# A change to a kernel

A Trainium2 kernel in Tile for eight cores. Each change is traced through the code before it is run; then its result is given, and at the end why.

## The inputs

From the reference program:

~~~python
kernel_name = 'mk_flamingo_gated_d1_seqx_r4_d8269b'
~~~

The reference program's inputs, by name, type and shape, before any split over the cores:

~~~text
x: bfloat16 [16, 256, 256]
ctx_1024: bfloat16 [16, 77, 256]
g_xattn: bfloat16 [1]
g_ffn: bfloat16 [1]
L0_xattn_ln_lat_w: bfloat16 [256]
L0_xattn_ln_lat_b: bfloat16 [256]
L0_xattn_ln_media_w: bfloat16 [256]
L0_xattn_ln_media_b: bfloat16 [256]
L0_xattn_Wq: bfloat16 [256, 512]
L0_xattn_Wkv: bfloat16 [256, 1024]
L0_xattn_Wo: bfloat16 [512, 256]
L0_ffn_W_fc: bfloat16 [1024, 256]
L0_ffn_b_fc: bfloat16 [1024]
L0_ffn_A_fc: bfloat16 [16, 256]
L0_ffn_B_fc: bfloat16 [1024, 16]
L0_ffn_W_proj: bfloat16 [256, 1024]
L0_ffn_b_proj: bfloat16 [256]
L0_ffn_A_proj: bfloat16 [16, 1024]
L0_ffn_B_proj: bfloat16 [256, 16]
~~~

## The kernel

This version passes the check below.

~~~python
from contextlib import ExitStack
from concourse import mybir
from concourse.libnrt import PhysicalAddress, get_dma_mask_from_physical, logical_to_physical_core_id
from concourse.masks import make_identity
F32 = mybir.dt.float32
F16 = mybir.dt.float16
BF16 = mybir.dt.bfloat16
ALU = mybir.AluOpType
AF = mybir.ActivationFunctionType
AX = mybir.AxisListType
ET = mybir.EngineType
EPS = 1e-5
MAGIC = 1536.0
ORDER = """
sx.0.0:V oa:G ag.0.0:V sx.0.1:V vv.0.0:V ag.0.1:V vv.0.1:V sc.0:V agc.0:V vvc.0:V px.0.0:G px.0.1:G xh.0.0:V
tx.0.0:P54 pc.0:G lnf:V xh.0.1:V hl:G sc.1:V ch.0:V tx.0.1:P ex.0.1:A4 tc.0:P3 agc.1:V ex.0.0:V5 ec.0.0:A3 ec.0.1:A3
qp.0.3:P5 qp.0.2:P4 vvc.1:V sx.1.0:V qp.0.1:P2 kp.0.0:P3 qm:V ag.1.0:V kp.0.1:P1 sx.1.1:V kc.0.1:P1 vv.1.0:V
kc.0.0:P3 kp.0.2:P0 pc.1:G eq.0.2:A4 eq.0.1:A2 kc.0.2:P0 eq.0.3:A5 ch.1:G ag.1.1:V px.1.0:G vv.1.1:V ek.0.2:A0 qb:G
ek.0.1:V1 xh.1.0:V kp.0.3:P5 kc.0.3:P5 ek.0.0:A3 tc.1:P4 px.1.1:G am.0.0.1:P1 ec.1.0:V4 ek.0.3:A5 xh.1.1:G
am.0.0.2:P0 qp.0.0:P2 ec.1.1:A4 vp.0.0:P3 tx.1.0:P54 mx.0.0.2:V0 tx.1.1:P eq.0.0:A2 vp.0.1:P2 mx.0.0.1:V1 ex.1.0:A5
qy:G ex.1.1:V4 ev.0.0:A3 am.0.0.3:P0 ev.0.1:A2 qa:V am.0.0.0:P1 kp.1.0:P5 kc.1.0:P5 ek.1.0:A5 qp.1.3:P4 qp.1.2:P3
eq.1.2:A3 kp.1.3:P2 mx.0.0.3:V0 mx.0.0.0:V1 qt:P5 qn:V5 sp.0.0:V am.0.1.0:P0 am.0.1.1:P1 kc.1.3:P2 mx.0.1.0:V0
sq.0.0:V qp.1.0:P5 eq.1.3:A4 qp.1.1:P4 kp.1.1:P3 ek.1.3:A2 eq.1.1:A4 sel:G eq.1.0:A5 fm.0.0:P2 kc.1.1:P3 am.1.1.3:P0
en.0.0:A2 kp.1.2:P4 kc.1.2:P4 ob:G ek.1.1:A3 qd:V ek.1.2:A4 mx.0.1.1:V1 qe:P5 mx.1.1.3:V0 tg:A am.0.1.3:P1
bs.0.0.2:P32 qs:V5 xp.0.0.2.1:A2 am.0.1.2:P0 mx.0.1.3:V1 bs.0.0.0:P54 xp.0.0.2.0:A3 am.1.0.2:P1 vp.1.2:P2 vp.0.2:P3
qi:V mx.0.1.2:V0 qj:V xp.0.0.0.0:A5 xp.0.0.0.1:A4 mx.1.0.2:V1 am.1.0.3:P0 ev.1.2:A2 ev.0.2:A3 bs.0.0.1:P54 qf:V
am.1.0.0:P1 sp.0.1:V sq.0.1:V fm.0.1:P2 xp.0.0.1.0:A5 en.0.1:A2 vp.1.1:P3 mx.1.0.3:V0 am.1.1.0:P0 mx.1.0.0:V1
bs.0.1.2:P52 xp.0.0.1.1:A4 ev.1.1:A3 am.1.0.1:P1 qq.0:V bs.0.1.0:P43 xp.0.1.2.0:A5 mx.1.1.0:V0 am.1.1.2:P0
xp.0.1.2.1:A2 pv.0.0.1:P5 mx.1.0.1:V1 bs.0.1.1:P21 mx.1.1.2:V0 xp.0.1.0.1:A3 am.1.1.1:P0 sp.1.0:V xp.0.1.0.0:A4
rc.0.0.1:V5 qq.1:G sq.1.0:V om.0.0.1:V5 mx.1.1.1:V0 xp.0.1.1.0:A2 vp.1.0:P4 fm.1.0:P5 xp.0.1.1.1:A1 pv.0.0.0:P3
qu:P2 rc.0.0.0:V3 en.1.0:A5 ev.1.0:A4 pv.0.1.1:P1 om.0.0.0:V3 pv.0.1.0:P5 qv.1:V2 fo.0.0:P4 qv.0:V2 rc.0.1.1:V1
sp.1.1:V om.0.1.1:V1 bs.1.0.0:P32 bpt:G rc.0.1.0:V5 om.0.1.0:V5 bs.1.0.2:P10 eo.0.0:A4 xp.1.0.0.0:A3 bs.1.0.1:P54
xp.1.0.0.1:A2 fo.0.1:P3 qc:V xp.1.0.1.0:A5 qw:P2 eo.0.1:V3 xp.1.0.2.0:A1 xp.1.0.2.1:A0 wo.0.1:P5 sq.1.1:V fm.1.1:P3
wo.0.0:P1 qx.0:V2 qx.1:V2 x2.0.1:V5 x2.0.0:V1 en.1.1:A3 xp.1.0.1.1:A4 bs.1.1.1:P32 pv.1.0.1:P5 s2.0.1:V
xp.1.1.1.1:A2 qz:G pv.1.0.0:P4 xp.1.1.1.0:A3 s2.0.0:V bs.1.1.2:P21 a2.0.1:V a2.0.0:V v2.0.1:V v2.0.0:V rc.1.0.1:V5
xp.1.1.2.0:A2 p2.0.1:G xp.1.1.2.1:A1 rc.1.0.0:V4 om.1.0.1:V5 p2.0.0:G bs.1.1.0:P30 xp.1.1.0.1:A0 om.1.0.0:V4
fo.1.0:P5 h2.0.1:V h2.0.0:V t2.0.0:P4 t2.0.1:P2 eo.1.0:V5 xp.1.1.0.0:A3 wo.1.0:P5 e2.0.0:V4 e2.0.1:V2 x2.1.0:V5
f1.0.1:P4 pv.1.1.1:P3 pv.1.1.0:P2 f1.0.4:P5 s2.1.0:V a2.1.0:V ge.0.1:A4 f1.0.6:P1 rs.0.0:G rc.1.1.1:V3 f1.0.0:P0
rc.1.1.0:V2 rs.0.1:G ge.0.4:A5 v2.1.0:V om.1.1.1:V3 f1.0.2:P4 f1.0.7:P5 om.1.1.0:V2 oc:G p2.1.0:G fo.1.1:P3
ge.0.0:A0 eo.1.1:V3 ge.0.2:A4 f1.0.3:P2 rs.1.0:G h2.1.0:V ge.0.3:A2 f1.0.5:P0 f2.0.1.0:P4 f2.0.1.1:P4 wo.1.1:P3
ge.0.5:A0 ge.0.7:A5 f2.0.0.0:P2 x2.1.1:V3 ge.0.6:A1 t2.1.0:P0 e2.1.0:A0 s2.1.1:V f2.0.1.2:P4 f2.0.1.3:P4 f2.0.1.4:P4
f2.0.0.1:P2 f2.0.1.5:P4 f2.0.0.2:P2 f1.1.6:P5 f2.0.1.6:P4 f2.0.1.7:P4 f1.1.2:P3 f1.1.1:P1 ge.1.6:A5 ge.1.2:A3
f1.1.4:P0 a2.1.1:V v2.1.1:V f1.1.5:P5 f2.0.0.3:P2 f2.0.0.4:P2 y.0.1:V4 rs.1.1:G f1.1.0:P3 ge.1.1:A1 ge.1.5:A5
ge.1.0:A3 f1.1.3:P4 p2.1.1:G f2.0.0.5:P2 f1.1.7:P1 f2.0.0.6:P2 h2.1.1:V ge.1.4:A0 ge.1.3:A4 t2.1.1:P5 f2.0.0.7:P2
f2.1.0.0:P3 e2.1.1:V5 f2.1.0.1:P3 y.0.0:V2 f2.1.0.2:P3 sd.0.1:G ge.1.7:A1 f2.1.0.3:P3 f1.2.3:P5 f1.2.0:P4
f2.1.0.4:P3 f1.2.2:P2 ge.2.3:A5 ge.2.0:A4 ge.2.2:A2 f2.1.0.5:P3 f1.2.1:P1 sd.0.0:G ge.2.1:A1 f1.2.5:P5 ge.2.5:A5
f2.1.0.6:P3 f2.1.0.7:P3 f1.2.4:P4 f1.2.6:P2 ge.2.4:A4 f2.1.1.0:P0 ge.2.6:A2 f1.2.7:P1 f2.1.1.1:P0 ge.2.7:A1
f2.1.1.2:P0 f2.1.1.3:P0 y.1.0:V3 f2.1.1.4:P0 f2.1.1.5:P0 f2.1.1.6:P0 f2.1.1.7:P0 sd.1.0:G y.1.1:V0 sd.1.1:G
"""
GROUPS = [[(0, 0), (0, 1)], [(1, 0)], [(1, 1)]]
def input_shard_spec():
    eight = ("core_a", "core_b", "hbm")
    return {
        "x": (eight, None, None),
        "ctx_1024": (eight, None, None),
        "L0_ffn_W_fc": (eight, None),
        "L0_ffn_b_fc": (eight,),
        "L0_ffn_B_fc": (eight, None),
        "L0_ffn_W_proj": (None, eight),
        "L0_ffn_A_proj": (None, eight),
    }
def kernel(tc, ins, outs):
    nc = tc.nc
    out = outs[0]
    groups = [list(range(8))]
    with (
        tc.sbuf_pool(name="const", bufs=1) as const,
        tc.sbuf_pool(name="work", bufs=2) as work,
        tc.sbuf_pool(name="small", bufs=4) as small,
        tc.psum_pool(name="psum", bufs=1) as psum,
        tc.manual_schedule(engines={ET.PE, ET.Activation, ET.DVE, ET.Pool}),
        ExitStack() as sends,
    ):
        def bank(k, shape, dtype):
            return psum.tile(shape, dtype, tag=f"bank{k}", name="ps")
        xin = const.tile([128, 2, 2, 256], BF16, name="xin")
        cin = const.tile([77, 2, 256], BF16, name="cin")
        lnw = const.tile([128, 4, 2], BF16, name="lnw")
        wq = const.tile([128, 2, 512], BF16, name="wq")
        wk = const.tile([128, 2, 512], BF16, name="wk")
        wv = const.tile([128, 2, 512], BF16, name="wv")
        wsl = const.tile([128, 512], BF16, name="wsl")
        bsl = const.tile([128, 3, 16], BF16, name="bsl")
        wo = const.tile([128, 4, 256], BF16, name="wo")
        afc = const.tile([16, 256], BF16, name="afc")
        apj = const.tile([16, 128], BF16, name="apj")
        bfs = const.tile([128, 1], BF16, name="bfs")
        bpj = const.tile([128, 256], BF16, name="bpj")
        gin = const.tile([128, 2], BF16, name="gin")
        def load(dst, src):
            nc.sync.dma_start(out=dst, in_=src)
        wkv = ins["L0_xattn_Wkv"].rearrange("(p c) n -> p c n", c=2)
        load(xin[:, 0], ins["x"][0].rearrange("(t p) d -> p t d", p=128))
        load(cin[:], ins["ctx_1024"].rearrange("b m d -> m b d"))
        load(wq[:], ins["L0_xattn_Wq"].rearrange("(p c) n -> p c n", c=2))
        for i, k in enumerate(("lat_w", "lat_b", "media_w", "media_b")):
            load(lnw[:, i], ins["L0_xattn_ln_" + k].rearrange("(p c) -> p c", c=2))
        load(wk[:], wkv[:, :, 0:512])
        load(xin[:, 1], ins["x"][1].rearrange("(t p) d -> p t d", p=128))
        load(wsl[:, 0:256], ins["L0_ffn_W_fc"][:, :])
        load(wsl[:, 256:512].rearrange("p (c f) -> p c f", c=2), ins["L0_ffn_W_proj"].rearrange("(c p) f -> p c f", p=128))
        load(wv[:], wkv[:, :, 512:1024])
        load(bsl[:, 0], ins["L0_ffn_B_fc"][:, :])
        load(bsl[:, 1:3], ins["L0_ffn_B_proj"].rearrange("(c p) r -> p c r", p=128))
        load(afc[:], ins["L0_ffn_A_fc"][:, :])
        load(apj[:], ins["L0_ffn_A_proj"][:, :])
        load(bfs[:], ins["L0_ffn_b_fc"][:].unsqueeze(1))
        load(wo[:], ins["L0_xattn_Wo"].rearrange("(c p) n -> p c n", p=128))
        load(gin[:, 0:1], ins["g_xattn"][:].partition_broadcast(128))
        load(gin[:, 1:2], ins["g_ffn"][:].partition_broadcast(128))
        load(bpj[:], ins["L0_ffn_b_proj"][:].partition_broadcast(128))
        pid = nc.sync.partition_id()
        zero = const.tile([128, 512], BF16, name="zero")
        nc.vector.memset(zero[:], 0.0)
        mhalf = const.tile([128, 4], F32, name="mhalf")
        nc.vector.memset(mhalf[:], -0.5)
        ones2 = const.tile([2, 128], BF16, name="ones2")
        nc.vector.memset(ones2[:], 1.0)
        warm = const.tile([128, 1], F32, name="warm")
        nc.scalar.activation(warm[:], mhalf[:, 0:1], AF.Exp)
        idb = const.tile([128, 128], BF16, name="idb")
        make_identity(nc, idb[:])
        idh = const.tile([128, 128], F16, name="idh")
        make_identity(nc, idh[:])
        ind = const.tile([128, 4], BF16, name="ind")
        sel = const.tile([128, 4, 128], BF16, name="sel")
        for k in (0, 1):
            bank(k, [128, 2, 512], F32)
        wps = bank(5, [128, 512], F32)
        for _ in range(9):
            nc.tensor.matmul(wps[:], lhsT=zero[:, 0:128], rhs=zero[:], start=True, stop=True)
        KN = (128, 128, 77)
        lnf = const.tile([128, 4, 2], F32, name="lnf")
        kvT = [const.tile([128, 2, 333], F16, name=f"kvT{b}") for b in range(2)]
        QT = [const.tile([128, 4, 256], F16, name=f"QT{b}") for b in range(2)]
        KT = [const.tile([128, 4, 333], F16, name=f"KT{b}") for b in range(2)]
        VA = [const.tile([128, 3, 8, 65], F16, name=f"VA{b}") for b in range(2)]
        NM = [[const.tile([128, 128], BF16, name=f"NM{b}{t}") for t in range(2)] for b in range(2)]
        HL = [[const.tile([128, 2, 64], BF16, name=f"HL{b}{t}") for t in range(2)] for b in range(2)]
        NMX = [[const.tile([128, 4, 2], F32, name=f"NMX{b}{t}") for t in range(2)] for b in range(2)]
        x2 = [const.tile([128, 2, 256], F32, name=f"x2_{b}") for b in range(2)]
        x2b = [const.tile([128, 2, 256], F32, name=f"x2b_{b}") for b in range(2)]
        O = [const.tile([128, 2, 8, 64], F16, name=f"O{b}") for b in range(2)]
        xT = [const.tile([128, 2, 128 * len(g)], F16, name=f"xT{i}") for i, g in enumerate(GROUPS)]
        hT = [const.tile([128, 8, 128 * len(g)], F16, name=f"hT{i}") for i, g in enumerate(GROUPS)]
        GROUP = {bt: (i, slice(k * 128, k * 128 + 128)) for i, g in enumerate(GROUPS) for k, bt in enumerate(g)}
        everyW = const.tile([128, 8, 514], F16, name="everyW")
        mineW = const.tile([128, 514], F16, name="mineW")
        q = const.tile([128, 512], F16, name="q")
        bT = const.tile([16, 3, 128], F16, name="bT")
        am8 = const.tile([128, 8, 2], F32, name="am8")
        am = const.tile([128, 2], F32, name="am")
        sc = const.tile([128, 2], F32, name="sc")
        inv = const.tile([128, 2], F32, name="inv")
        inv2 = const.tile([128, 2], F32, name="inv2")
        fin = const.tile([128, 1], F32, name="fin")
        tg = const.tile([128, 2], F32, name="tg")
        bpt = const.tile([128, 256], F32, name="bpt")
        mine = [const.tile([128, 2, 256], BF16, name=f"mine{b}") for b in range(2)]
        every = [const.tile([128, 8, 256], BF16, name=f"every{k}") for k in range(4)]
        for b in range(2):
            nc.gpsimd.memset(VA[b][:, :, :, 64:65], 1.0)
        Z = {}
        def copy(e, out, in_):
            if e == "A":
                nc.scalar.copy(out, in_)
            elif e == "G":
                nc.gpsimd.tensor_copy(out, in_)
            else:
                nc.vector.tensor_copy(out, in_)
        def put(name, key, shape, dtype):
            Z[(name, *key)] = small.tile(shape, dtype, tag=f"{name}{key}", bufs=1, name=name)
            return Z[(name, *key)]
        def bn(name, key, src):
            n = src.shape[0]
            nc.vector.bn_stats(out=put(name, key, [128, 6], F32)[:n], in_=src)
        def ag(name, dst, key, n):
            nc.vector.bn_aggr(out=put(dst, key, [128, 2], F32)[:n], in_=Z[(name, *key)][:n])
        def power(name, src, key, n):
            nc.gpsimd.tensor_tensor(out=put(name, key, [128, 1], F32)[:n], in0=Z[(src, *key)][:n], in1=mhalf[:n, 0:1], op=ALU.pow)
        def center(e, dst, src, m, r, n):
            if e == "G":
                nb = small.tile([128, 1], F32, tag="nb", bufs=8, name="nb")
                nc.gpsimd.tensor_scalar(nb[:n], m[:n, 0:1], r[:n], -1.0, op0=ALU.mult, op1=ALU.mult)
                nc.gpsimd.tensor_scalar(dst, src, r[:n], nb[:n], op0=ALU.mult, op1=ALU.add)
            else:
                nc.vector.tensor_scalar(dst, src, m[:n, 0:1], r[:n], op0=ALU.subtract, op1=ALU.mult)
        def op_lnf(e, k):
            nc.vector.tensor_copy(lnf[:], lnw[:])
        def op_sx(e, k, b, t):
            bn("sx", (b, t), xin[:, b, t])
        def op_ag(e, k, b, t):
            ag("sx", "mx", (b, t), 128)
        def op_vv(e, k, b, t):
            nc.vector.tensor_scalar(put("vx", (b, t), [128, 1], F32)[:], Z["mx", b, t][:, 1:2], 1.0 + EPS, EPS * EPS, op0=ALU.mult, op1=ALU.add)
        def op_px(e, k, b, t):
            power("rx", "vx", (b, t), 128)
        def op_xh(e, k, b, t):
            center(e, put("xh", (b, t), [128, 256], F16)[:], xin[:, b, t], Z["mx", b, t], Z["rx", b, t], 128)
        def op_tx(e, k, b, t):
            if t == 0:
                Z["tx", b] = [bank(k[c], [128, 256], F16) for c in range(2)]
            for c in range(2):
                nc.tensor.transpose(Z["tx", b][c][:, t * 128 : (t + 1) * 128], Z["xh", b, t][:, c::2], idh[:])
        def affine(e, dst, src, i, c):
            w, a = lnf[:, i, c : c + 1], lnf[:, i + 1, c : c + 1]
            if e == "A":
                nc.scalar.activation(dst, src, AF.Identity, scale=w, bias=a)
            else:
                nc.vector.tensor_scalar(dst, src, w, a, op0=ALU.mult, op1=ALU.add)
        def op_ex(e, k, b, c):
            affine(e, kvT[b][:, c, 0:256], Z["tx", b][c][:], 0, c)
        def op_sc(e, k, b):
            bn("sc", (b,), cin[:, b])
        def op_agc(e, k, b):
            ag("sc", "mc", (b,), 77)
        def op_vvc(e, k, b):
            nc.vector.tensor_scalar(put("vc", (b,), [128, 1], F32)[:77], Z["mc", b][:77, 1:2], EPS, None, op0=ALU.add)
        def op_pc(e, k, b):
            power("rc", "vc", (b,), 77)
        def op_ch(e, k, b):
            center(e, put("ch", (b,), [128, 256], F16)[:77], cin[:, b], Z["mc", b], Z["rc", b], 77)
        def op_tc(e, k, b):
            Z["tc", b] = bank(k[0], [128, 2, 128], F16)
            for c in range(2):
                nc.tensor.transpose(Z["tc", b][:, c, 0:77], Z["ch", b][:77, c::2], idh[0:77, 0:77])
        def op_ec(e, k, b, c):
            affine(e, kvT[b][:, c, 256:333], Z["tc", b][:, c, 0:77], 2, c)
        def op_sel(e, k):
            nc.gpsimd.tensor_tensor(out=ind[:], in0=idb[:, 0:8:2], in1=idb[:, 8:16:2], op=ALU.add)
            nc.gpsimd.tensor_tensor(out=ind[:], in0=ind[:], in1=idb[:, 65:73:2], op=ALU.add)
            nc.gpsimd.tensor_tensor(out=ind[:], in0=ind[:], in1=idb[:, 73:81:2], op=ALU.add)
            nc.gpsimd.tensor_copy(sel[:], ind[:].unsqueeze(2).to_broadcast([128, 4, 128]))
        def op_hl(e, k):
            for b in range(2):
                for t in range(2):
                    nc.gpsimd.memset(HL[b][t][:], 0.0)
        def op_kp(e, k, b, hp):
            ps = Z["kp", b, hp] = bank(k[0], [128, 512], F32)
            for c in range(2):
                nc.tensor.matmul(ps[:, 0:256], lhsT=wk[:, c, hp * 128 : (hp + 1) * 128], rhs=kvT[b][:, c, 0:256], start=c == 0, stop=c == 1)
        def op_kc(e, k, b, hp):
            for c in range(2):
                nc.tensor.matmul(Z["kp", b, hp][:, 256:333], lhsT=wk[:, c, hp * 128 : (hp + 1) * 128], rhs=kvT[b][:, c, 256:333], start=c == 0, stop=c == 1)
        def op_ek(e, k, b, hp):
            copy(e, KT[b][:, hp], Z["kp", b, hp][:, 0:333])
        def op_qp(e, k, b, hp):
            ps = Z["qp", b, hp] = bank(k[0], [128, 512], F32)
            for c in range(2):
                nc.tensor.matmul(ps[:, 0:256], lhsT=wq[:, c, hp * 128 : (hp + 1) * 128], rhs=kvT[b][:, c, 0:256], start=c == 0, stop=c == 1)
        def op_eq(e, k, b, hp):
            copy(e, QT[b][:, hp], Z["qp", b, hp][:, 0:256])
        def op_vp(e, k, b, kt):
            n = KN[kt]
            ps = Z["vp", b, kt] = bank(k[0], [128, 512], F32)
            for c in range(2):
                nc.tensor.matmul(ps[:n, :], lhsT=kvT[b][:, c, kt * 128 : kt * 128 + n], rhs=wv[:, c, :], start=c == 0, stop=c == 1)
        def op_ev(e, k, b, kt):
            n = KN[kt]
            copy(e, VA[b][:n, kt, :, 0:64], Z["vp", b, kt][:n, :].rearrange("p (h d) -> p h d", h=8))
        def op_am(e, k, b, qt, hp):
            ps = Z["am", b, qt, hp] = bank(k[0], [128, 2, 512], F32)
            for j in range(2):
                pp = slice(64 * j, 64 * j + 64)
                nc.tensor.matmul(ps[:, j, 0:333], lhsT=QT[b][pp, hp, qt * 128 : (qt + 1) * 128], rhs=KT[b][pp, hp, :], start=True, stop=True)
        def op_mx(e, k, b, qt, hp):
            nc.vector.tensor_reduce(NMX[b][qt][:, hp], Z["am", b, qt, hp][:, :, 0:333], axis=AX.X, op=ALU.max, negate=True)
        def nmb(b, qt):
            return NMX[b][qt][:].rearrange("p i j -> p (i j)").unsqueeze(1).to_broadcast([128, 2, 8])
        def op_sp(e, k, b, qt):
            nc.vector.tensor_copy(HL[b][qt][:, :, 0:8], nmb(b, qt))
        def op_sq(e, k, b, qt):
            nc.vector.tensor_tensor(out=HL[b][qt][:, :, 8:16], in0=nmb(b, qt), in1=HL[b][qt][:, :, 0:8], op=ALU.subtract)
        def op_fm(e, k, b, qt):
            pt = Z["fm", b, qt] = bank(k[0], [128, 128], BF16)
            nc.tensor.transpose(pt[:], HL[b][qt][:].rearrange("p a b -> p (a b)"), idb[:])
        def op_en(e, k, b, qt):
            copy(e, NM[b][qt][:], Z["fm", b, qt][:])
        def op_bs(e, k, b, qt, kt):
            n = KN[kt]
            ks = slice(kt * 128, kt * 128 + n)
            qs = slice(qt * 128, (qt + 1) * 128)
            ps = Z["bs", b, qt, kt] = [bank(k[j], [128, 4, 128], F32) for j in range(2)]
            for hp in range(4):
                for j in range(2):
                    pp = slice(64 * j, 64 * j + 64)
                    nc.tensor.matmul(ps[j][:n, hp], lhsT=KT[b][pp, hp, ks], rhs=QT[b][pp, hp, qs], start=True, stop=False)
                for j in range(2):
                    pp = slice(64 * j, 64 * j + 64)
                    nc.tensor.matmul(ps[j][:n, hp], lhsT=sel[pp, hp, 0:n], rhs=NM[b][qt][pp, :], start=False, stop=True)
        def op_xp(e, k, b, qt, kt, j):
            n = KN[kt]
            p = Z["P", b, qt, kt, j] = const.tile([128, 4, 128], F16, name=f"P{b}{qt}{kt}{j}")
            nc.scalar.activation(p[:n], Z["bs", b, qt, kt][j][:n], AF.Exp, scale=8.0)
        def op_pv(e, k, b, qt, g):
            ps = Z["pv", b, qt, g] = bank(k[0], [128, 4, 65], F32)
            for hh in range(4):
                hp, j = 2 * g + hh // 2, hh % 2
                for kt in range(3):
                    n = KN[kt]
                    nc.tensor.matmul(ps[:, hh, :], lhsT=Z["P", b, qt, kt, j][:n, hp], rhs=VA[b][:n, kt, 2 * hp + j, :], start=kt == 0, stop=kt == 2)
        def op_rc(e, k, b, qt, g):
            nc.vector.reciprocal(put("sm", (b, qt, g), [128, 4, 1], F32)[:], Z["pv", b, qt, g][:, :, 64:65])
        def op_om(e, k, b, qt, g):
            r = Z["sm", b, qt, g]
            nc.vector.tensor_tensor(out=O[b][:, qt, g * 4 : g * 4 + 4], in0=Z["pv", b, qt, g][:, :, 0:64], in1=r[:].to_broadcast([128, 4, 64]), op=ALU.mult)
        def op_fo(e, k, b, qt):
            pt = Z["fo", b, qt] = bank(k[0], [128, 4, 128], F16)
            Of = O[b][:, qt].rearrange("p h d -> p (h d)")
            for c in range(4):
                nc.tensor.transpose(pt[:, c], Of[:, c * 128 : (c + 1) * 128], idh[:])
        def op_eo(e, k, b, qt):
            copy(e, put("OT", (b, qt), [128, 4, 128], F16)[:], Z["fo", b, qt][:])
        def op_wo(e, k, b, qt):
            ps = Z["wo", b, qt] = bank(k[0], [128, 256], F32)
            for c in range(4):
                nc.tensor.matmul(ps[:], lhsT=Z["OT", b, qt][:, c], rhs=wo[:, c], start=c == 0, stop=c == 3)
        def op_x2(e, k, b, qt):
            nc.vector.scalar_tensor_tensor(out=x2[b][:, qt], in0=Z["wo", b, qt][:], scalar=tg[:, 0:1], in1=xin[:, b, qt], op0=ALU.mult, op1=ALU.add)
        def op_tg(e, k):
            nc.scalar.activation(tg[:], gin[:], AF.Tanh)
        def op_bpt(e, k):
            nc.gpsimd.tensor_scalar(bpt[:], bpj[:], tg[:, 1:2], 0.0, op0=ALU.mult, op1=ALU.add)
        def op_qm(e, k):
            nc.vector.tensor_reduce(am[:], wsl[:].rearrange("p (w f) -> p w f", w=2), axis=AX.X, op=ALU.max, apply_absolute_value=True)
        def begin(tile_list, sems):
            sends.close()
            Z["cc"] = sends.enter_context(tc.collective(replica_groups=groups, shared_outs=[t[:] for t in tile_list], sems=sems))
        def broadcast(dst, src):
            cc = Z["cc"]
            inc = cc.remote_dma_broadcast_einops(dst[:], src[:], remote_sem=cc.sems[0], repeat="R p f -> S p R f")
            cc.wait_inc(cc.sems[0], inc, acquire=[dst[:]])
        def op_oa(e, k):
            begin([am8], 1)
        def op_ob(e, k):
            begin([everyW], 1)
        def op_oc(e, k):
            begin(every, 8)
        def op_qb(e, k):
            broadcast(am8, am)
        def op_qa(e, k):
            nc.vector.tensor_reduce(put("amb", (), [128, 2], BF16)[:], am8[:].rearrange("p r w -> p w r"), axis=AX.X, op=ALU.max)
        def op_qt(e, k):
            Z["qt"] = bank(k[0], [2, 128], BF16)
            nc.tensor.transpose(Z["qt"][:], Z["amb",][:], idb[:])
        def op_qn(e, k):
            nc.vector.tensor_reduce(put("m2", (), [2, 1], F32)[:], Z["qt"][:], axis=AX.X, op=ALU.max)
        def op_qd(e, k):
            nc.vector.tensor_scalar(put("dg", (), [2, 2], BF16)[:], idb[0:2, 0:2], Z["m2",][:], None, op0=ALU.mult)
        def op_qe(e, k):
            Z["qe"] = bank(k[0], [128, 2], F32)
            nc.tensor.matmul(Z["qe"][:], lhsT=ones2[:], rhs=Z["dg",][:], start=True, stop=True)
        def op_qs(e, k):
            nc.vector.tensor_scalar(sc[:], Z["qe"][:], 1.0 / 127.0, None, op0=ALU.mult)
        def op_qi(e, k):
            nc.vector.reciprocal(inv[:], sc[:])
        def op_qj(e, k):
            nc.vector.tensor_scalar(inv2[:], inv[:], 2.0, None, op0=ALU.mult)
        def op_qq(e, k, i):
            s = slice(i * 256, (i + 1) * 256)
            (nc.gpsimd if e == "G" else nc.vector).tensor_scalar(q[:, s], wsl[:, s], inv[:, i : i + 1], MAGIC, op0=ALU.mult, op1=ALU.add)
        def op_qc(e, k):
            nc.vector.tensor_scalar(q[:], q[:], MAGIC + 127.0, MAGIC - 128.0, op0=ALU.min, op1=ALU.max)
        def op_qu(e, k):
            Z["qu"] = bank(k[0], [16, 3, 128], BF16)
            for t in range(3):
                nc.tensor.transpose(Z["qu"][:, t], bsl[:, t], idb[:])
        def op_qv(e, k, i):
            s = slice(0, 1) if i == 0 else slice(1, 3)
            nc.vector.tensor_scalar(bT[:, s], Z["qu"][:, s], inv2[0:16, i : i + 1], None, op0=ALU.mult)
        def op_qw(e, k):
            ps = Z["qw"] = bank(k[0], [128, 512], F32)
            for c in range(2):
                nc.tensor.matmul(ps[:, c * 128 : (c + 1) * 128], lhsT=afc[:, c * 128 : (c + 1) * 128], rhs=bT[:, 0], start=c == 0, stop=False)
                nc.tensor.matmul(ps[:, c * 128 : (c + 1) * 128], lhsT=q[:, c * 128 : (c + 1) * 128], rhs=idh[:], start=False, stop=False)
            nc.tensor.matmul(ps[:, 256:512], lhsT=apj[:], rhs=bT[:, 1:3].rearrange("p c o -> p (c o)"), start=False, stop=False)
            for c in range(2):
                nc.tensor.matmul(ps[:, 256 + c * 128 : 384 + c * 128], lhsT=q[:, 256 + c * 128 : 384 + c * 128], rhs=idh[:], start=False, stop=c == 1)
        def op_qf(e, k):
            nc.vector.tensor_tensor(out=fin[:], in0=sc[:, 1:2], in1=tg[:, 1:2], op=ALU.mult)
        def op_qx(e, k, i):
            s = slice(i * 256, (i + 1) * 256)
            if i == 0:
                nc.vector.tensor_scalar(mineW[:, s], Z["qw"][:, s], MAGIC, sc[:, 0:1], op0=ALU.subtract, op1=ALU.mult)
            else:
                nc.vector.tensor_scalar(mineW[:, s], Z["qw"][:, s], MAGIC, None, op0=ALU.subtract)
        def op_qy(e, k):
            copy(e, mineW[:, 512:514].bitcast(F32), bfs[:])
        def op_qz(e, k):
            broadcast(everyW, mineW)
        def op_s2(e, k, b, t):
            bn("s2", (b, t), x2[b][:, t])
        def op_a2(e, k, b, t):
            ag("s2", "m2", (b, t), 128)
        def op_v2(e, k, b, t):
            nc.vector.tensor_scalar(put("v2", (b, t), [128, 1], F32)[:], Z["m2", b, t][:, 1:2], EPS, None, op0=ALU.add)
        def op_p2(e, k, b, t):
            power("r2", "v2", (b, t), 128)
        def op_h2(e, k, b, t):
            center(e, put("h2", (b, t), [128, 256], F16)[:], x2[b][:, t], Z["m2", b, t], Z["r2", b, t], 128)
        def op_t2(e, k, b, t):
            pt = Z["t2", b, t] = bank(k[0], [128, 2, 128], F16)
            for c in range(2):
                nc.tensor.transpose(pt[:, c], Z["h2", b, t][:, c * 128 : (c + 1) * 128], idh[:])
        def op_e2(e, k, b, t):
            i, s = GROUP[b, t]
            copy(e, xT[i][:, :, s], Z["t2", b, t][:])
        def op_rs(e, k, b, t):
            nc.gpsimd.tensor_tensor(out=x2b[b][:, t], in0=x2[b][:, t], in1=bpt[:], op=ALU.add)
        def op_f1(e, k, i, t):
            n = 128 * len(GROUPS[i])
            ps = Z["f1", i, t] = bank(k[0], [128, 512], F32)
            for c in range(2):
                nc.tensor.matmul(ps[:, 0:n], lhsT=everyW[:, t, c * 128 : (c + 1) * 128], rhs=xT[i][:, c], start=c == 0, stop=c == 1)
        def op_ge(e, k, i, t):
            n = 128 * len(GROUPS[i])
            nc.scalar.activation(hT[i][:, t], Z["f1", i, t][:, 0:n], AF.Gelu, bias=everyW[:, t, 512:514].bitcast(F32))
        def op_f2(e, k, b, qt, t):
            i, s = GROUP[b, qt]
            if t == 0:
                Z["f2", b, qt] = bank(k[0], [128, 256], F32)
            nc.tensor.matmul(Z["f2", b, qt][:], lhsT=hT[i][:, t, s], rhs=everyW[:, t, 256:512], start=t == 0, stop=t == 7)
        def op_y(e, k, b, qt):
            nc.vector.scalar_tensor_tensor(out=mine[b][:, qt], in0=Z["f2", b, qt][:], scalar=fin[:, 0:1], in1=x2b[b][:, qt], op0=ALU.mult, op1=ALU.add)
        ov = out.rearrange("(r b) (t p) d -> b t p r d", b=2, p=128)
        def op_sd(e, k, b, t):
            cc = Z["cc"]
            i = 2 * b + t
            for arm in tc.SwitchCoreId([ET.Pool], n=256):
                rank = arm.logical % 8
                node = arm.node_id_4
                phys = [logical_to_physical_core_id(arm.logical - rank + r, node) for r in range(8)]
                if rank == 0:
                    cc.wait_entry_barrier(synchronizes=[every[i][:]])
                    cc.wait_inc(cc.sems[i], 7 * 8, acquire=[every[i][:]])
                else:
                    to = PhysicalAddress.from_phys(phys[0], node_id=node)
                    usable = get_dma_mask_from_physical(phys[rank], phys[0])
                    mask = sum([1 << k for k in range(16) if usable >> k & 1][:8])
                    cc.remote_dma(
                        every[i][:, rank], mine[b][:, t], remote_sem=cc.sems[i], pid=to.pnc, routing_id=to.rid,
                        dma_engine_mask=mask, local_sem=cc.sems[4 + i],
                    )
                    cc.wait_inc(cc.sems[4 + i], 8, acquire_for_writing=[mine[b][:, t]])
            with tc.If(pid == 0):
                nc.sync.dma_start(out=ov[b, t][:, 0], in_=mine[b][:, t])
                nc.sync.dma_start(out=ov[b, t][:, 1:8], in_=every[i][:, 1:8])
        ops = {k[3:]: f for k, f in locals().items() if k.startswith("op_")}
        for item in ORDER.split():
            what, where = item.split(":")
            name, *args = what.split(".")
            ops[name](where[0], [int(c) for c in where[1:]], *map(int, args))
~~~

## The check

Each version is built for the chip and then run in the instruction-level simulator with its race detector on. The run must end, and the outputs must be finite and agree with the reference within bounds. A version can fail by a data race, a semaphore race, a deadlock, NaN or inf, wrong values, a read of memory that it has not written, or a refusal by the build. The simulator fills memory that was never written with NaN and refuses most reads of bytes that still belong to an earlier tile. Tile gives a tile its slot at its first write; tiles of one tag take their slots in the order in which the code first writes them, while other ready work may be reordered; a deadlock over slots is found when the kernel is built.

## Change 1, to the kernel above

~~~diff
--- before.py
+++ after.py
@@ -12,41 +12,46 @@
 EPS = 1e-5
 MAGIC = 1536.0
 ORDER = """
-sx.0.0:V oa:G ag.0.0:V sx.0.1:V vv.0.0:V ag.0.1:V vv.0.1:V sc.0:V agc.0:V vvc.0:V px.0.0:G px.0.1:G xh.0.0:V
-tx.0.0:P54 pc.0:G lnf:V xh.0.1:V hl:G sc.1:V ch.0:V tx.0.1:P ex.0.1:A4 tc.0:P3 agc.1:V ex.0.0:V5 ec.0.0:A3 ec.0.1:A3
-qp.0.3:P5 qp.0.2:P4 vvc.1:V sx.1.0:V qp.0.1:P2 kp.0.0:P3 qm:V ag.1.0:V kp.0.1:P1 sx.1.1:V kc.0.1:P1 vv.1.0:V
-kc.0.0:P3 kp.0.2:P0 pc.1:G eq.0.2:A4 eq.0.1:A2 kc.0.2:P0 eq.0.3:A5 ch.1:G ag.1.1:V px.1.0:G vv.1.1:V ek.0.2:A0 qb:G
-ek.0.1:V1 xh.1.0:V kp.0.3:P5 kc.0.3:P5 ek.0.0:A3 tc.1:P4 px.1.1:G am.0.0.1:P1 ec.1.0:V4 ek.0.3:A5 xh.1.1:G
-am.0.0.2:P0 qp.0.0:P2 ec.1.1:A4 vp.0.0:P3 tx.1.0:P54 mx.0.0.2:V0 tx.1.1:P eq.0.0:A2 vp.0.1:P2 mx.0.0.1:V1 ex.1.0:A5
-qy:G ex.1.1:V4 ev.0.0:A3 am.0.0.3:P0 ev.0.1:A2 qa:V am.0.0.0:P1 kp.1.0:P5 kc.1.0:P5 ek.1.0:A5 qp.1.3:P4 qp.1.2:P3
-eq.1.2:A3 kp.1.3:P2 mx.0.0.3:V0 mx.0.0.0:V1 qt:P5 qn:V5 sp.0.0:V am.0.1.0:P0 am.0.1.1:P1 kc.1.3:P2 mx.0.1.0:V0
-sq.0.0:V qp.1.0:P5 eq.1.3:A4 qp.1.1:P4 kp.1.1:P3 ek.1.3:A2 eq.1.1:A4 sel:G eq.1.0:A5 fm.0.0:P2 kc.1.1:P3 am.1.1.3:P0
-en.0.0:A2 kp.1.2:P4 kc.1.2:P4 ob:G ek.1.1:A3 qd:V ek.1.2:A4 mx.0.1.1:V1 qe:P5 mx.1.1.3:V0 tg:A am.0.1.3:P1
-bs.0.0.2:P32 qs:V5 xp.0.0.2.1:A2 am.0.1.2:P0 mx.0.1.3:V1 bs.0.0.0:P54 xp.0.0.2.0:A3 am.1.0.2:P1 vp.1.2:P2 vp.0.2:P3
-qi:V mx.0.1.2:V0 qj:V xp.0.0.0.0:A5 xp.0.0.0.1:A4 mx.1.0.2:V1 am.1.0.3:P0 ev.1.2:A2 ev.0.2:A3 bs.0.0.1:P54 qf:V
-am.1.0.0:P1 sp.0.1:V sq.0.1:V fm.0.1:P2 xp.0.0.1.0:A5 en.0.1:A2 vp.1.1:P3 mx.1.0.3:V0 am.1.1.0:P0 mx.1.0.0:V1
-bs.0.1.2:P52 xp.0.0.1.1:A4 ev.1.1:A3 am.1.0.1:P1 qq.0:V bs.0.1.0:P43 xp.0.1.2.0:A5 mx.1.1.0:V0 am.1.1.2:P0
-xp.0.1.2.1:A2 pv.0.0.1:P5 mx.1.0.1:V1 bs.0.1.1:P21 mx.1.1.2:V0 xp.0.1.0.1:A3 am.1.1.1:P0 sp.1.0:V xp.0.1.0.0:A4
-rc.0.0.1:V5 qq.1:G sq.1.0:V om.0.0.1:V5 mx.1.1.1:V0 xp.0.1.1.0:A2 vp.1.0:P4 fm.1.0:P5 xp.0.1.1.1:A1 pv.0.0.0:P3
-qu:P2 rc.0.0.0:V3 en.1.0:A5 ev.1.0:A4 pv.0.1.1:P1 om.0.0.0:V3 pv.0.1.0:P5 qv.1:V2 fo.0.0:P4 qv.0:V2 rc.0.1.1:V1
-sp.1.1:V om.0.1.1:V1 bs.1.0.0:P32 bpt:G rc.0.1.0:V5 om.0.1.0:V5 bs.1.0.2:P10 eo.0.0:A4 xp.1.0.0.0:A3 bs.1.0.1:P54
-xp.1.0.0.1:A2 fo.0.1:P3 qc:V xp.1.0.1.0:A5 qw:P2 eo.0.1:V3 xp.1.0.2.0:A1 xp.1.0.2.1:A0 wo.0.1:P5 sq.1.1:V fm.1.1:P3
-wo.0.0:P1 qx.0:V2 qx.1:V2 x2.0.1:V5 x2.0.0:V1 en.1.1:A3 xp.1.0.1.1:A4 bs.1.1.1:P32 pv.1.0.1:P5 s2.0.1:V
-xp.1.1.1.1:A2 qz:G pv.1.0.0:P4 xp.1.1.1.0:A3 s2.0.0:V bs.1.1.2:P21 a2.0.1:V a2.0.0:V v2.0.1:V v2.0.0:V rc.1.0.1:V5
-xp.1.1.2.0:A2 p2.0.1:G xp.1.1.2.1:A1 rc.1.0.0:V4 om.1.0.1:V5 p2.0.0:G bs.1.1.0:P30 xp.1.1.0.1:A0 om.1.0.0:V4
-fo.1.0:P5 h2.0.1:V h2.0.0:V t2.0.0:P4 t2.0.1:P2 eo.1.0:V5 xp.1.1.0.0:A3 wo.1.0:P5 e2.0.0:V4 e2.0.1:V2 x2.1.0:V5
-f1.0.1:P4 pv.1.1.1:P3 pv.1.1.0:P2 f1.0.4:P5 s2.1.0:V a2.1.0:V ge.0.1:A4 f1.0.6:P1 rs.0.0:G rc.1.1.1:V3 f1.0.0:P0
-rc.1.1.0:V2 rs.0.1:G ge.0.4:A5 v2.1.0:V om.1.1.1:V3 f1.0.2:P4 f1.0.7:P5 om.1.1.0:V2 oc:G p2.1.0:G fo.1.1:P3
-ge.0.0:A0 eo.1.1:V3 ge.0.2:A4 f1.0.3:P2 rs.1.0:G h2.1.0:V ge.0.3:A2 f1.0.5:P0 f2.0.1.0:P4 f2.0.1.1:P4 wo.1.1:P3
-ge.0.5:A0 ge.0.7:A5 f2.0.0.0:P2 x2.1.1:V3 ge.0.6:A1 t2.1.0:P0 e2.1.0:A0 s2.1.1:V f2.0.1.2:P4 f2.0.1.3:P4 f2.0.1.4:P4
-f2.0.0.1:P2 f2.0.1.5:P4 f2.0.0.2:P2 f1.1.6:P5 f2.0.1.6:P4 f2.0.1.7:P4 f1.1.2:P3 f1.1.1:P1 ge.1.6:A5 ge.1.2:A3
-f1.1.4:P0 a2.1.1:V v2.1.1:V f1.1.5:P5 f2.0.0.3:P2 f2.0.0.4:P2 y.0.1:V4 rs.1.1:G f1.1.0:P3 ge.1.1:A1 ge.1.5:A5
-ge.1.0:A3 f1.1.3:P4 p2.1.1:G f2.0.0.5:P2 f1.1.7:P1 f2.0.0.6:P2 h2.1.1:V ge.1.4:A0 ge.1.3:A4 t2.1.1:P5 f2.0.0.7:P2
-f2.1.0.0:P3 e2.1.1:V5 f2.1.0.1:P3 y.0.0:V2 f2.1.0.2:P3 sd.0.1:G ge.1.7:A1 f2.1.0.3:P3 f1.2.3:P5 f1.2.0:P4
-f2.1.0.4:P3 f1.2.2:P2 ge.2.3:A5 ge.2.0:A4 ge.2.2:A2 f2.1.0.5:P3 f1.2.1:P1 sd.0.0:G ge.2.1:A1 f1.2.5:P5 ge.2.5:A5
-f2.1.0.6:P3 f2.1.0.7:P3 f1.2.4:P4 f1.2.6:P2 ge.2.4:A4 f2.1.1.0:P0 ge.2.6:A2 f1.2.7:P1 f2.1.1.1:P0 ge.2.7:A1
-f2.1.1.2:P0 f2.1.1.3:P0 y.1.0:V3 f2.1.1.4:P0 f2.1.1.5:P0 f2.1.1.6:P0 f2.1.1.7:P0 sd.1.0:G y.1.1:V0 sd.1.1:G
+sx.0.0:V sx.0.1:V ag.0.0:V vv.0.0:V ag.0.1:V oa:G sc.0:V vv.0.1:V agc.0:V px.0.0:G px.0.1:G sc.1:V vvc.0:V xh.0.0:V
+xh.0.1:V pc.0:G lnf:V agc.1:V sel:G tx.0.0:P54 ch.0:V tx.0.1:P tc.0:P3 ex.0.0:V5 vvc.1:V ex.0.1:A4 qp.0.2:P5
+sx.1.1:V ec.0.1:A3 ec.0.0:A3 sx.1.0:V kp.0.3:P4 ag.1.1:V ag.1.0:V qp.0.1:P2 vv.1.1:V vv.1.0:V kp.0.2:P3 kp.0.1:P1
+kc.0.2:P3 hl:G eq.0.1:A2 pc.1:G eq.0.2:A5 kc.0.1:P1 qp.0.0:P2 kp.0.0:P5 qm:V ek.0.2:A3 eq.0.0:A2 kc.0.0:P5 px.1.1:G
+qb:G ek.0.0:A5 ek.0.1:V1 kc.0.3:P4 px.1.0:G am.0.0.1:P1 xh.1.1:V ch.1:V mx.0.0.1:V1 am.0.0.2:P0 qp.0.3:P3 tc.1:P5
+xh.1.0:G ek.0.3:A4 eq.0.3:A3 vp.0.0:P2 ec.1.1:A5 tx.1.0:P41 mx.0.0.2:V0 tx.1.1:P ex.1.1:V1 ec.1.0:A5 vp.0.1:P3
+am.0.0.3:P0 am.0.0.0:P1 ev.0.0:A2 ev.0.1:A3 ex.1.0:V4 qp.1.2:P5 qa:V kp.1.3:P4 kp.1.0:P3 qp.1.3:P2 eq.1.2:A5
+mx.0.0.3:V0 qt:P5 eq.1.3:A2 mx.0.0.0:V1 qn:V5 kc.1.0:P3 sp.0.0:V am.0.1.0:P0 am.0.1.1:P1 mx.0.1.0:V0 kc.1.3:P4
+qp.1.0:P5 sq.0.0:V qp.1.1:P2 ek.1.0:A3 ek.1.3:A4 mx.0.1.1:V1 kp.1.1:P3 eq.1.0:A5 fm.0.0:P4 kc.1.1:P3 eq.1.1:A2
+en.0.0:A4 am.1.1.3:P0 kp.1.2:P5 qd:V kc.1.2:P5 ek.1.1:A3 qe:P4 am.0.1.3:P1 bs.0.0.2:P32 qy:G mx.1.1.3:V0 ek.1.2:A5
+qs:V4 mx.0.1.3:V1 am.0.1.2:P0 mx.0.1.2:V0 tg:A xp.0.0.2.0:A3 qi:V xp.0.0.2.1:A2 bs.0.0.0:P54 qf:V am.1.0.2:P1
+vp.1.2:P3 vp.0.2:P2 sp.0.1:V xp.0.0.0.0:A5 xp.0.0.0.1:A4 ob:G ev.1.2:A3 qj:V am.1.0.3:P0 sq.0.1:V bs.0.0.1:P54
+mx.1.0.2:V1 qq.0:V ev.0.2:A2 am.1.0.0:P1 mx.1.0.3:V0 xp.0.0.1.0:A5 fm.0.1:P3 mx.1.0.0:V1 vp.1.1:P2 am.1.1.0:P0
+en.0.1:A3 bs.0.1.2:P53 mx.1.1.0:V0 xp.0.0.1.1:A4 ev.1.1:A2 am.1.0.1:P1 bs.0.1.0:P42 xp.0.1.2.1:A3 am.1.1.2:P0
+xp.0.1.2.0:A5 xp.0.1.0.0:A4 mx.1.0.1:V1 xp.0.1.0.1:A2 pv.0.0.1:P3 bs.0.1.1:P51 mx.1.1.2:V0 am.1.1.1:P0 sp.1.0:V
+vp.1.0:P4 rc.0.0.1:V3 qq.1:G qc:V pv.0.0.0:P2 om.0.0.1:V3 mx.1.1.1:V0 sq.1.0:V rc.0.0.0:V2 om.0.0.0:V2 xp.0.1.1.0:A5
+xp.0.1.1.1:A1 qu:P5 pv.0.1.0:P3 sp.1.1:V rc.0.1.0:V3 sq.1.1:V bpt:G om.0.1.0:V3 ev.1.0:A4 qv.0:V5 fm.1.0:P4 qv.1:V5
+pv.0.1.1:P1 fo.0.0:P2 en.1.0:A4 rc.0.1.1:V1 om.0.1.1:V1 eo.0.0:A2 bs.1.0.1:P40 bs.1.0.0:P53 xp.1.0.1.0:A4
+bs.1.0.2:P21 fo.0.1:P4 xp.1.0.1.1:A0 xp.1.0.2.0:A2 eo.0.1:A4 xp.1.0.0.1:A3 qw:P0 wo.0.1:P4 qx.0:V0 qx.1:V0 fm.1.1:P3
+wo.0.0:P2 xp.1.0.0.0:A5 en.1.1:A3 bs.1.1.1:P53 x2.0.1:V4 xp.1.0.2.1:A1 pv.1.0.1:P4 qz:G x2.0.0:V2 s2.0.1:V
+xp.1.1.1.1:A3 s2.0.0:V xp.1.1.1.0:A5 a2.0.1:V v2.0.1:V rs.0.1:G pv.1.0.0:P2 bs.1.1.0:P31 bs.1.1.2:P50 a2.0.0:V
+p2.0.1:G rc.1.0.1:V4 v2.0.0:V rc.1.0.0:V2 om.1.0.1:V4 xp.1.1.0.1:A1 xp.1.1.2.0:A5 p2.0.0:G om.1.0.0:V2 h2.0.1:V
+fo.1.0:P4 h2.0.0:V xp.1.1.0.0:A3 eo.1.0:V4 t2.0.1:P2 t2.0.0:P1 e2.0.0:V1 wo.1.0:P5 e2.0.1:V2 x2.1.0:V5 f1.0.1:P4
+xp.1.1.2.1:A0 ge.0.1:A4 pv.1.1.0:P3 pv.1.1.1:P2 f1.0.0:P5 rc.1.1.0:V3 f1.0.2:P1 f1.0.7:P0 s2.1.0:V rc.1.1.1:V2
+ge.0.0:A5 ge.0.2:A1 om.1.1.1:V2 f1.0.4:P4 om.1.1.0:V3 ge.0.7:A0 f1.0.6:P2 fo.1.1:P5 rs.0.0:G a2.1.0:V ge.0.4:A4
+f2.0.1.0.0:P3 oc:G v2.1.0:V f1.0.3:P1 ge.0.3:A1 eo.1.1:V5 f2.0.1.0.1:P3 p2.1.0:G f1.0.5:P0 h2.1.0:V wo.1.1:P5
+f2.0.1.0.2:P3 x2.1.1:V5 s2.1.1:V ge.0.6:A2 t2.1.0:P4 f2.0.0.0.0:P2 f2.0.1.0.3:P3 a2.1.1:V f2.0.1.0.4:P3 rs.1.0:G
+v2.1.1:V f2.0.0.0.1:P2 ge.0.5:A0 f2.0.1.0.5:P3 f2.0.1.0.6:P3 e2.1.0:A4 f2.0.1.0.7:P3 f1.1.7:P5 f1.1.6:P4 rs.1.1:G
+p2.1.1:G f1.1.2:P1 ge.1.6:A4 f2.0.0.0.2:P2 ge.1.7:A5 ge.1.2:A1 f1.1.4:P0 y.0.1.0:V3 f2.0.0.0.3:P2 f2.0.0.0.4:P2
+f1.1.0:P4 h2.1.1:V f2.0.0.0.5:P2 sd.0.1.0:G f1.1.1:P5 ge.1.0:A4 f2.0.0.0.6:P2 f1.1.3:P3 ge.1.1:A5 ge.1.3:A3
+f1.1.5:P1 t2.1.1:P4 f2.0.0.0.7:P2 e2.1.1:V4 f2.1.0.0.0:P5 f2.1.0.0.1:P5 ge.1.4:A0 f2.1.0.0.2:P5 f2.1.0.0.3:P5
+y.0.0.0:V2 f1.2.3:P4 f1.2.2:P3 ge.1.5:A1 ge.2.3:A4 f2.1.0.0.4:P5 ge.2.2:A3 f1.2.1:P2 ge.2.1:A2 f1.2.0:P1
+f2.1.0.0.5:P5 f2.1.0.0.6:P5 ge.2.0:A1 f2.1.0.0.7:P5 f1.2.5:P4 f1.2.4:P3 sd.0.0.0:G y.1.0.0:V5 f1.2.7:P2 f1.2.6:P0
+sd.1.0.0:G f2.1.1.1.0:P1 ge.2.5:A4 f2.1.1.1.1:P1 f2.1.1.1.2:P1 ge.2.4:A3 f2.1.1.0.0:P4 f2.1.1.1.3:P1 ge.2.6:A0
+f2.1.1.0.1:P4 f2.1.1.0.2:P4 f2.1.1.1.4:P1 f2.1.1.0.3:P4 ge.2.7:A2 f2.1.1.1.5:P1 f2.1.1.0.4:P4 f2.1.1.1.6:P1
+f2.1.1.0.5:P4 f2.1.1.1.7:P1 f2.1.1.0.6:P4 y.1.1.1:V1 f2.1.1.0.7:P4 y.1.1.0:V4 sd.1.1.1:G sd.1.1.0:G
 """
+WHOLE = (slice(0, 256),)
+HALVES = (slice(0, 128), slice(128, 256))
+SPLIT = ((1, 1),)
 GROUPS = [[(0, 0), (0, 1)], [(1, 0)], [(1, 1)]]
 def input_shard_spec():
     eight = ("core_a", "core_b", "hbm")
@@ -156,8 +161,7 @@
         fin = const.tile([128, 1], F32, name="fin")
         tg = const.tile([128, 2], F32, name="tg")
         bpt = const.tile([128, 256], F32, name="bpt")
-        mine = [const.tile([128, 2, 256], BF16, name=f"mine{b}") for b in range(2)]
-        every = [const.tile([128, 8, 256], BF16, name=f"every{k}") for k in range(4)]
+        every = [const.tile([128, 8, c.stop - c.start], BF16, name="every") for bt in GROUP for c in (HALVES if bt in SPLIT else WHOLE)]
         for b in range(2):
             nc.gpsimd.memset(VA[b][:, :, :, 64:65], 1.0)
         Z = {}
@@ -335,7 +339,7 @@
         def op_ob(e, k):
             begin([everyW], 1)
         def op_oc(e, k):
-            begin(every, 8)
+            begin(every, 2 * len(every))
         def op_qb(e, k):
             broadcast(am8, am)
         def op_qa(e, k):
@@ -415,36 +419,45 @@
         def op_ge(e, k, i, t):
             n = 128 * len(GROUPS[i])
             nc.scalar.activation(hT[i][:, t], Z["f1", i, t][:, 0:n], AF.Gelu, bias=everyW[:, t, 512:514].bitcast(F32))
-        def op_f2(e, k, b, qt, t):
+        PARTS = {bt: HALVES if bt in SPLIT else WHOLE for bt in GROUP}
+        PIECE = {key: i for i, key in enumerate((b, t, h) for b, t in GROUP for h in range(len(PARTS[b, t])))}
+        def op_f2(e, k, b, qt, h, t):
             i, s = GROUP[b, qt]
+            c = PARTS[b, qt][h]
             if t == 0:
-                Z["f2", b, qt] = bank(k[0], [128, 256], F32)
-            nc.tensor.matmul(Z["f2", b, qt][:], lhsT=hT[i][:, t, s], rhs=everyW[:, t, 256:512], start=t == 0, stop=t == 7)
-        def op_y(e, k, b, qt):
-            nc.vector.scalar_tensor_tensor(out=mine[b][:, qt], in0=Z["f2", b, qt][:], scalar=fin[:, 0:1], in1=x2b[b][:, qt], op0=ALU.mult, op1=ALU.add)
+                Z["f2", b, qt, h] = bank(k[0], [128, 256], F32)
+            n = c.stop - c.start
+            o = slice(256 + c.start, 256 + c.stop)
+            nc.tensor.matmul(Z["f2", b, qt, h][:, 0:n], lhsT=hT[i][:, t, s], rhs=everyW[:, t, o], start=t == 0, stop=t == 7)
+        def op_y(e, k, b, qt, h):
+            c = PARTS[b, qt][h]
+            n = c.stop - c.start
+            nc.vector.scalar_tensor_tensor(
+                out=every[PIECE[b, qt, h]][:, 0], in0=Z["f2", b, qt, h][:, 0:n], scalar=fin[:, 0:1], in1=x2b[b][:, qt, c], op0=ALU.mult, op1=ALU.add
+            )
         ov = out.rearrange("(r b) (t p) d -> b t p r d", b=2, p=128)
-        def op_sd(e, k, b, t):
+        def op_sd(e, k, b, t, h):
             cc = Z["cc"]
-            i = 2 * b + t
+            i = PIECE[b, t, h]
+            buf = every[i]
             for arm in tc.SwitchCoreId([ET.Pool], n=256):
                 rank = arm.logical % 8
                 node = arm.node_id_4
                 phys = [logical_to_physical_core_id(arm.logical - rank + r, node) for r in range(8)]
                 if rank == 0:
-                    cc.wait_entry_barrier(synchronizes=[every[i][:]])
-                    cc.wait_inc(cc.sems[i], 7 * 8, acquire=[every[i][:]])
+                    cc.wait_entry_barrier(synchronizes=[buf[:, 1:8]])
+                    cc.wait_inc(cc.sems[i], 7 * 8, acquire=[buf[:, 1:8]])
                 else:
                     to = PhysicalAddress.from_phys(phys[0], node_id=node)
                     usable = get_dma_mask_from_physical(phys[rank], phys[0])
                     mask = sum([1 << k for k in range(16) if usable >> k & 1][:8])
                     cc.remote_dma(
-                        every[i][:, rank], mine[b][:, t], remote_sem=cc.sems[i], pid=to.pnc, routing_id=to.rid,
-                        dma_engine_mask=mask, local_sem=cc.sems[4 + i],
+                        buf[:, rank], buf[:, 0], remote_sem=cc.sems[i], pid=to.pnc, routing_id=to.rid,
+                        dma_engine_mask=mask, local_sem=cc.sems[len(every) + i],
                     )
-                    cc.wait_inc(cc.sems[4 + i], 8, acquire_for_writing=[mine[b][:, t]])
+                    cc.wait_inc(cc.sems[len(every) + i], 8, acquire_for_writing=[buf[:, 0]])
             with tc.If(pid == 0):
-                nc.sync.dma_start(out=ov[b, t][:, 0], in_=mine[b][:, t])
-                nc.sync.dma_start(out=ov[b, t][:, 1:8], in_=every[i][:, 1:8])
+                nc.sync.dma_start(out=ov[b, t][:, :, PARTS[b, t][h]], in_=buf[:])
         ops = {k[3:]: f for k, f in locals().items() if k.startswith("op_")}
         for item in ORDER.split():
             what, where = item.split(":")
~~~

### Trace

1. The hunks, in diff order.
   - `ORDER` is rewritten. `op_f2`, `op_y` and `op_sd` gain an argument `h`, and PSUM tags `bank0` to `bank5` are used in another sequence.
   - `WHOLE`, `HALVES` and `SPLIT = ((1, 1),)` are added.
   - `mine` is removed. `every` becomes a list over `GROUP`, each tile `[128, 8, 256]` or `[128, 8, 128]`, and `name=f"every{k}"` becomes `name="every"`.
   - `op_oc` asks for `2 * len(every)` semaphores.
   - `PARTS` and `PIECE` are added. `op_f2` accumulates a column piece and `op_y` writes `every[...][:, 0]`.
   - `op_sd` sends from `buf[:, 0]` into `buf[:, rank]`, with `sems[i]` and `sems[len(every) + i]`, and one store replaces two.

2. Indices. `GROUP` is built before `everyW`, so it exists where `every` is built. Its keys run (0,0), (0,1), (1,0), (1,1). `PIECE` gives (0,0,0)=0, (0,1,0)=1, (1,0,0)=2, (1,1,0)=3, (1,1,1)=4. The comprehension for `every` makes five tiles in the same order: widths 256, 256, 256, 128, 128. Index and width agree for every piece.

3. Semaphores. `len(every)` is 5, so `begin(every, 10)`. Remote arrivals use 0 to 4 and local completions use 5 to 9. For i = 4 the local one is `cc.sems[9]`, the last. Rank 0 waits for `7 * 8` = 56: seven senders, each with a mask cut by `[:8]`, so 8 increments each. A sender waits for 8 on its own local semaphore. No index is shared between pieces, so this closes on `cc.sems[len(every) + i]`.

4. `op_f2` and `op_y`. For (1,1), h = 1: `c` = 128..256, `o` = 384..512, `n` = 128. The weight columns 256..512 of `everyW` hold the projection, so `o` selects its second half. The output is `[:, 0:128]`, in its own tile: h = 1 in bank 1, h = 0 in bank 4. The Trainium skill says that a `first_mm` clears bits for the whole bank on the quadrants it writes. The two interleaved groups lie in different banks, so neither clears the other. `op_y` reads one PSUM tensor and one SBUF tensor and writes bf16 to SBUF, which is legal for the Vector engine. `x2b[b][:, qt, c]` has width 128 to match.

5. The store. `ov[b, t][:, :, PARTS[b, t][h]]` is p, r, d with d of 256 or 128, and `buf[:]` is `[128, 8, n]`. Shapes match. On core 0, row 0 is written by `op_y` and rows 1 to 7 by the senders, covered by `acquire=[buf[:, 1:8]]`. Other cores skip it under `tc.If(pid == 0)`.

6. Does the new `ORDER` keep each bank free before its next owner?
   - First trips: `tx.0.0:P54` is read by `ex.0.0:V5` and `ex.0.1:A4` before `qp.0.2:P5` and `kp.0.3:P4`. `tc.0:P3` is read by both `ec` items before `kp.0.2:P3`.
   - Middle: `tx.1.0:P41` follows `mx.0.0.1:V1` and `ek.0.3:A4`, and `ex.1.1:V1` precedes `am.0.0.0:P1`. `qe:P4` follows `en.0.0:A4`, and `bs.0.0.0:P54` follows `qs:V4` and `ek.1.2:A5`.
   - Last: `f2.1.1.0.0:P4` follows `ge.2.5:A4`, and `f2.1.1.1.0:P1` follows `ge.2.0:A1`.
   - No owner in these stretches is allocated before its predecessor's reader.

7. Producers before consumers. `sel:G` stands before `bs.0.0.2`, `hl:G` before `sp.0.0`, and `oa:G` before `qb:G`. `ob:G` precedes `qz:G`, and `oc:G` precedes `y.0.1.0`. `rs.0.1`, `rs.0.0`, `rs.1.0` and `rs.1.1` all precede their `y`. `f2.0.1.0.5` follows `ge.0.5`, and `f2.1.1.1.5` follows `ge.2.5`. This part closes.

8. Which slots do the five `every` tiles own? The pool is `tc.sbuf_pool(name="const", bufs=1)`, and the tile line gives neither `tag` nor `bufs`. In Tile, tiles of one tag share the pool's `bufs` slots unless the tile call gives its own `bufs`, and an untagged tile without `offset=` takes its name as tag. The passing code used `every0` to `every3`, four tags with one slot each. The changed line calls each of the five `"every"`: one tag, one slot, sized to the largest, 8 × 256 × 2 = 4096 bytes a partition. Elsewhere, untagged tiles in `const` carry distinct names (`f"kvT{b}"`, `f"P{b}{qt}{kt}{j}"`), while repeated names such as `"ps"` and `put`'s `name` come with an explicit `tag`. That use is consistent with the name being the tag.

9. Can one slot serve five tiles in turn? `op_oc` runs `begin(every, ...)`, which passes `shared_outs=[t[:] for t in tile_list]`, all five at once, to one collective. It is entered on the `sends` stack, and the next `sends.close()` comes only at the end of the kernel. After `oc`, tile 1 is written by `y.0.1.0`, tile 0 by `y.0.0.0`, then tiles 2, 4 and 3, all while that collective is open. The second tile to take the slot must wait for release of the first, and the release depends on all accessors of the first. The collective that holds the first as a shared output also needs the second. Pool work follows the manual order, so the later `sd` stay behind the opening in `oc`. That is a cycle over one slot.

10. Could the cycle be absent? If the collective did not pin its shared outputs, the slot would pass from tile to tile after each store. Order within the tag is a second question there. The list order is 0, 1, 2, 3, 4, while `y` first writes 1, then 0, then 2, 4, 3. Reuse would also let a sender's bytes for the next piece land on core 0 before its previous store had read the slot, since the entry barrier is met once for the collective. That would be a race, but it comes only if slots can be assigned at all. The internals of `tc.collective` are not printed, so the exact form of the pin is not visible.

11. Weighing. Indices, semaphores, shapes, the column split and the bank order hold. The fault that stands is the single tag `"every"` with one slot for five buffers that must live together, and it is independent of timing. It would be met first, when slots are assigned at build, as a deadlock. A remote-write race on the shared bytes ranks second. A pass would need untagged tiles of one name to receive separate slots, which the tag rule contradicts. The forecast is a deadlock.

Verdict before the run: it deadlocks (chance of passing: 10 in 100).

### Result

The version deadlocked.

~~~text
concourse.bass_interp.DeadlockException: Deadlock detected!
Tile every_223 (needed by I-1055, InstRemoteDMABroadcastHostgenTriggerAnt from kernel.py::332) is waiting for a slot of tag 'every' (without tag= or offset=, a tile's tag is its name) of pool 'const' (bufs=1); all of that tag's slots are held by every_222.
Tile every_224 (needed by I-1055, InstRemoteDMABroadcastHostgenTriggerAnt from kernel.py::332) is waiting for a slot of tag 'every' (without tag= or offset=, a tile's tag is its name) of pool 'const' (bufs=1); all of that tag's slots are held by every_222.
Tile every_225 (needed by I-1055, InstRemoteDMABroadcastHostgenTriggerAnt from kernel.py::332) is waiting for a slot of tag 'every' (without tag= or offset=, a tile's tag is its name) of pool 'const' (bufs=1); all of that tag's slots are held by every_222.
Tile every_226 (needed by I-1055, InstRemoteDMABroadcastHostgenTriggerAnt from kernel.py::332) is waiting for a slot of tag 'every' (without tag= or offset=, a tile's tag is its name) of pool 'const' (bufs=1); all of that tag's slots are held by every_222.
If the tiles on a line above must be live at the same time, raise bufs= for their tag or give some of them another tag.
Core 0, ins I-1056, InstRegisterAlu from kernel.py::332 deadlocked waiting for instruction I-1055, InstRemoteDMABroadcastHostgenTriggerAnt from kernel.py::332 to start in instruction I-1056
Core 0, ins I-1067, InstTensorTensor from kernel.py::184 deadlocked waiting for instruction I-1056, InstRegisterAlu from kernel.py::332 to start in instruction I-1067
Core 0, ins I-1072, InstTensorScalarPtr from kernel.py::191 deadlocked waiting for instruction I-1067, InstTensorTensor from kernel.py::184 to complete in instruction I-1072
Core 0, ins I-1079, InstTensorScalarPtr from kernel.py::323 deadlocked waiting for instruction I-1072, InstTensorScalarPtr from kernel.py::191 to start in instruction I-1079
[cut]
~~~

## Trying a fix

Steps 8 and 9 found it. I-1055 needs all five shared outputs, yet every_222 holds the only slot of tag 'every' in 'const' (bufs=1), so every_223 to every_226 wait. Each buffer needs its own slot; distinct names supply it. The printed log is cut.

~~~diff
--- before.py
+++ after.py
@@ -162,5 +162,5 @@
         tg = const.tile([128, 2], F32, name="tg")
         bpt = const.tile([128, 256], F32, name="bpt")
-        every = [const.tile([128, 8, c.stop - c.start], BF16, name="every") for bt in GROUP for c in (HALVES if bt in SPLIT else WHOLE)]
+        every = [const.tile([128, 8, c.stop - c.start], BF16, name=f"every{bt[0]}{bt[1]}{c.start}") for bt in GROUP for c in (HALVES if bt in SPLIT else WHOLE)]
         for b in range(2):
             nc.gpsimd.memset(VA[b][:, :, :, 64:65], 1.0)
~~~

The names become every000, every010, every100, every110 and every11128, five tags with one slot each, so the collective can hold all five. They take 3 × 4096 + 2 × 2048 = 16384 bytes a partition, equal to the old four, and mine is gone, so space is no risk. The rewritten ORDER, the ten semaphores and the sends out of row 0 have not run yet and could hide a second fault. A pass is likely. Chance of passing: 87 in 100.

The patched version passed the check.

The run confirms that five tags with one slot each remove the deadlock, and that the new `ORDER`, the ten semaphores and the sends from row 0 pass beside them; the patched version was not run on a chip. It proves none of those hunks alone. The patch cures the fault and adds no order. It gives up no part of the change. The message also names the other mend, a larger `bufs=` for the tag.

## Why change 1 failed

The rule that decides the case is that a tile given neither `tag=` nor `offset=` has its name as its tag, and the message itself states it. In a pool with `bufs=1`, one name then means one slot unless the tile call gives its own `bufs=`, however many tiles a comprehension builds.

Before the change, `name=f"every{k}"` gave four tiles four tags and so four slots.

On a chip. The build stops while the instructions are being ordered, so no program exists and nothing reaches a chip.

The trace in hindsight. Steps 8 and 9 decided it, and their rule and count hold.

Step 6 holds where it looked: between `en.0.0:A4` and `qe:P4`, for one, nothing else claims bank 4. Step 11 extends this to the whole bank order, which the step had only sampled; the patched version passed with the same `ORDER`.

Step 9 placed the cycle at "The second tile to take the slot must wait", through the later `y` and `sd`; the message puts it earlier, at the collective's own instruction I-1055, which needs tiles that wait for the slot.

Step 10 left open whether the collective pins its outputs; the message settles that. Its remote-write race needs a shared slot, which the patched version lacks.

To carry over. When a list of individually named tiles becomes a comprehension with one fixed name, count the tiles that must live together against the `bufs` slots of that name, since the tag of a tile without `tag=` or `offset=` is its name.
